# A change to a kernel

A Trainium2 kernel in Tile. Each change is traced through the code before it is run; then its result is given, and at the end why.

## The inputs

From the reference program:

~~~python
kernel_name = 'mk_adj_resnorm_d4_adj_512_c2cbe0'
~~~

The reference program's inputs, by name, type and shape:

~~~text
x: float32 [128, 128, 512]
adj: float32 [128, 128]
L0_gnn_weight: float32 [512, 512]
L0_gnn_bias: float32 [512]
L1_gnn_W: float32 [512, 512]
L1_gnn_a: float32 [1024, 1]
L1_gnn_beta: float32 [1]
L2_gnn_b: float32 [128]
L3_gnn_w_qkv: float32 [512, 1536]
L3_gnn_w_proj: float32 [512, 512]
L3_gnn_b_proj: float32 [512]
L3_gnn_ln_gamma: float32 [512]
L3_gnn_ln_beta: float32 [512]
~~~

## The kernel

This version passes the check below.

~~~python
from contextlib import ExitStack
import concourse.bass as bass
import concourse.tile as tile
from concourse import mybir
from concourse._compat import with_exitstack
from concourse.masks import make_identity
F32 = mybir.dt.float32
AF = mybir.ActivationFunctionType
ALU = mybir.AluOpType
AX = mybir.AxisListType
PSUM = bass.MemoryType.PSUM
ENG = mybir.EngineType
P = 128
D = 512
K = D // P
G = 2
H = 8
HD = D // H
S = 32
Q = P // S
ALPHA = 0.2
EPS = 1e-5
MASKED = -1e30
BUFS = {
    "tr": 3, "mm": 5,
    "x": 16, "yT": 4, "z": 2, "e": 2, "et": 1, "eT": 2, "ex": 2, "xT": 2, "v": 6, "qkT": 3,
    "pr": 2, "pt": 1, "xt": 2, "prT": 2, "oT": 2, "o": 2,
}
TAIL = 8
LATER = 12
MARGIN = 1.0
LAND, ROW_LAND = 2.0, 0.0053
class Event:
    def __init__(self, count=1):
        self.left, self.at, self.chains = count, 0.0, []
class Plan:
    def __init__(self):
        self.free, self.requests = {}, []
        self.slots = {name: [0.0] * n for name, n in BUFS.items()}
        self.next = dict.fromkeys(BUFS, 0)
        self.now = 0.0
    def use(self, engine, work, take=None, late=0.05, urgent=False, follow=False):
        names = take if callable(take) else lambda: (take,) if take else ()
        return engine, work, names, late, 0 if follow else 1 if urgent else 2
    def start(self, chain, rank):
        self.step({"chain": chain, "rank": rank, "ready": self.now}, None)
    def done(self, event, late=0.0):
        event.left -= 1
        event.at = max(event.at, self.now + late)
        if not event.left:
            for r in event.chains:
                r["ready"] = max(r["ready"], event.at)
                self.step(r, None)
    def give(self, slot):
        name, i = slot
        self.slots[name][i] = self.now
    def step(self, r, value):
        for want in iter(lambda: r["chain"].send(value), None):
            if not isinstance(want, Event):
                r["want"] = want
                self.requests.append(r)
                return
            if want.left:
                want.chains.append(r)
                return
            r["ready"], value = max(r["ready"], want.at), None
    def at(self, r):
        engine, _, take, _, order = r["want"]
        early = min(MARGIN, r["ready"] / 20) if engine == "PE" and order else 0.0
        t = max(r["ready"] + early, self.free.get(engine, 0.0))
        names = take()
        for n, name in enumerate(names):
            i = (self.next[name] + names[:n].count(name)) % BUFS[name]
            t = max(t, self.slots[name][i])
        return t
    def run(self):
        while self.requests:
            t, _, _, n = min(
                (self.at(r), r["want"][4], r["rank"], n) for n, r in enumerate(self.requests)
            )
            assert t < float("inf"), "the chains wait for each other"
            r = self.requests.pop(n)
            engine, work, take, late, _ = r["want"]
            self.free[engine] = t + work
            self.now = r["ready"] = t + work + late
            got = []
            for name in take():
                i = self.next[name]
                self.slots[name][i] = float("inf")
                self.next[name] = (i + 1) % BUFS[name]
                got.append((name, i))
            self.step(r, got[0] if len(got) == 1 else got)
@with_exitstack
def gnn_stack_kernel(
    ctx: ExitStack,
    tc: tile.TileContext,
    x: bass.AP,
    adj: bass.AP,
    w0: bass.AP,
    bias0: bass.AP,
    w1: bass.AP,
    a: bass.AP,
    beta1: bass.AP,
    b2: bass.AP,
    w_qkv: bass.AP,
    w_proj: bass.AP,
    b_proj: bass.AP,
    gamma: bass.AP,
    beta3: bass.AP,
    out: bass.AP,
):
    nc = tc.nc
    NB = x.shape[0]
    dram = ctx.enter_context(tc.tile_pool(name="dram", bufs=4, space=bass.MemoryType.DRAM))
    const = ctx.enter_context(tc.tile_pool(name="const", bufs=1))
    work = ctx.enter_context(tc.tile_pool(name="work", bufs=2))
    small = ctx.enter_context(tc.tile_pool(name="small", bufs=12))
    one = ctx.enter_context(tc.tile_pool(name="one", bufs=1))
    ps = ctx.enter_context(tc.tile_pool(name="ps", bufs=1, space=PSUM))
    plan = Plan()
    use, give, done = plan.use, plan.give, plan.done
    def buf(shape, name):
        return work.tile(shape, F32, name=name, bufs=BUFS[name])
    def bank(shape, name):
        return ps.tile(shape, F32, name=name, bufs=BUFS[name])
    def rows(src, n):
        return bass.AP(tensor=src.tensor, offset=src.offset, ap=[[0, P], [1, n]])
    def mean_rstd(src):
        yield use("DVE", 1.03)
        st = small.tile([P, 6], F32, name="st")
        nc.vector.bn_stats(st, src)
        mv = small.tile([P, 2], F32, name="mv")
        nc.vector.bn_aggr(mv, st)
        ve = small.tile([P, 1], F32, name="ve")
        nc.vector.tensor_scalar(ve, mv[:, 1:2], EPS, None, op0=ALU.add)
        yield use("POOL", 0.65, late=0.1, urgent=True)
        rstd = small.tile([P, 1], F32, name="rstd")
        nc.gpsimd.tensor_tensor(rstd, ve, neghalf, op=ALU.pow)
        return mv, rstd
    def layernorm_act(xb):
        mv, rstd = yield from mean_rstd(xb)
        yield use("DVE", 0.21)
        nmr = small.tile([P, 1], F32, name="nmr")
        nc.vector.tensor_scalar(nmr, mv[:, 0:1], rstd, -1.0, op0=ALU.mult, op1=ALU.mult)
        yield use("ACT", 0.81)
        nc.scalar.activation(xb, xb, AF.Identity, bias=nmr, scale=rstd)
    def layernorm_dve(xb):
        mv, rstd = yield from mean_rstd(xb)
        yield use("DVE", 0.67)
        nc.vector.tensor_scalar(xb, xb, mv[:, 0:1], rstd, op0=ALU.subtract, op1=ALU.mult)
    def pool_add(dst, other, event, after=None):
        if after:
            yield after
        yield use("POOL", 1.4)
        nc.gpsimd.tensor_tensor(dst, dst, other, op=ALU.add)
        done(event)
    def product(lhs, rhs):
        p = bank([P, D], "mm")
        for k in range(K):
            nc.tensor.matmul(p, lhs(k), rhs(k), start=(k == 0), stop=(k == K - 1))
        return p
    def mixed(xb, nodes):
        b0, b1 = yield use("PE", 0.91, lambda: ("tr", "yT"), late=0.2)
        p = bank([P, K, P], "tr")
        for k in range(K):
            nc.tensor.matmul(p[:, k, :], xb[:, k * P : (k + 1) * P], nodes, start=True, stop=True)
        yield use("ACT", 0.6, urgent=True)
        yT = buf([P, K, P], "yT")
        nc.scalar.copy(yT, p)
        give(b0)
        return yT, b1
    def to_rows(turned, scratch):
        nc.sync.dma_start(scratch, turned)
    def from_rows(dst, scratch):
        nc.sync.dma_start(dst, scratch.rearrange("(a r) c f -> (r c) a f", a=Q))
    ident = const.tile([P, P], F32, name="ident")
    make_identity(nc, ident)
    neghalf = const.tile([P, 1], F32, name="neghalf")
    nc.gpsimd.memset(neghalf, -0.5)
    adj_sb = const.tile([P, P], F32, name="adj_sb")
    adjT = const.tile([P, P], F32, name="adjT")
    adj_cols = const.tile([P, Q, S], F32, name="adj_cols")
    ident_cols = const.tile([P, Q, S], F32, name="ident_cols")
    maskb = const.tile([P, P], F32, name="maskb")
    beta_id = const.tile([P, P], F32, name="beta_id")
    wa_rows = const.tile([P, 2, D], F32, name="wa_rows")
    beta1_sb = const.tile([P, 1], F32, name="beta1_sb")
    b2_sb = const.tile([P, 1], F32, name="b2_sb")
    w0_sb = const.tile([P, K, D], F32, name="w0_sb")
    w1_sb = const.tile([P, K, D], F32, name="w1_sb")
    wqkv_sb = const.tile([P, K, 3 * D], F32, name="wqkv_sb")
    wproj_sb = const.tile([P, K, D], F32, name="wproj_sb")
    bias0_sb = const.tile([P, D], F32, name="bias0_sb")
    bproj_sb = const.tile([P, D], F32, name="bproj_sb")
    gamma_sb = const.tile([P, D], F32, name="gamma_sb")
    beta3_sb = const.tile([P, D], F32, name="beta3_sb")
    xs, x_slot = {}, {}
    loaded = [Event() for _ in range(NB)]
    adj_in, adj_ready, bias0_in, w1_in = (Event() for _ in range(4))
    w0_chunk = [Event() for _ in range(K)]
    scalars_in, w3_in, wa_ready = (Event() for _ in range(3))
    queue = [LAND]
    def landing(event, rows_of_2k):
        queue[0] = max(queue[0], plan.now + LAND) + rows_of_2k * ROW_LAND
        done(event, queue[0] - plan.now)
    def load(i):
        x_slot[i] = yield use("SP", 0.5, "x")
        xs[i] = buf([P, D], "x")
        nc.sync.dma_start(xs[i], x[i])
        landing(loaded[i], P)
    def matrix(dst, src):
        nc.sync.dma_start(dst, src.rearrange("(k p) o -> p k o", p=P))
    def loads():
        yield use("SP", 0.4)
        nc.sync.dma_start(adj_sb, adj)
        landing(adj_in, P // 4)
        yield from load(0)
        for k in range(K):
            yield use("SP", 0.4)
            nc.sync.dma_start(w0_sb[:, k, :], w0[k * P : (k + 1) * P])
            landing(w0_chunk[k], P)
        yield from load(1)
        yield use("SP", 0.4)
        nc.sync.dma_start(bias0_sb, rows(bias0, D))
        landing(bias0_in, P)
        for i in range(2, 4):
            yield from load(i)
        slot = yield use("SP", 1.0, "pr")
        matrix(w1_sb, w1)
        a_sb = buf([P, H, P], "pr").rearrange("p (s k) f -> p s (k f)", s=2)
        nc.sync.dma_start(a_sb, rows(a, 2 * D).rearrange("p (s f) -> p s f", s=2))
        landing(w1_in, (K + 2) * P)
        plan.start(logit_rows(a_sb, slot), 0)
        for i in range(4, 8):
            yield from load(i)
        yield use("SP", 1.0)
        nc.sync.dma_start(beta1_sb, rows(beta1, 1))
        nc.sync.dma_start(
            b2_sb, bass.AP(tensor=b2.tensor, offset=b2.offset, ap=[[1, P], [1, 1]])
        )
        landing(scalars_in, 2 * P)
        for i in range(8, 12):
            yield from load(i)
        yield use("SP", 2.5)
        for q in range(Q):
            nc.sync.dma_start(
                wqkv_sb[q::Q], w_qkv[q * P : (q + 1) * P].rearrange("(k r) o -> r k o", r=S)
            )
        matrix(wproj_sb, w_proj)
        for dst, src in ((bproj_sb, b_proj), (gamma_sb, gamma), (beta3_sb, beta3)):
            nc.sync.dma_start(dst, rows(src, D))
        landing(w3_in, (4 * K + 3) * P)
        for i in range(12, NB):
            yield from load(i)
    def adjacency():
        b0 = yield use("PE", 2.5, "tr")
        p = bank([P, K, P], "tr")
        for i in range(12):
            nc.tensor.transpose(p[:, i % K, :], ident, ident)
        give(b0)
        yield adj_in
        b0 = yield use("PE", 0.3, "tr", late=0.2, urgent=True)
        p = bank([P, K, P], "tr")
        nc.tensor.transpose(p[:, 0, :], adj_sb, ident)
        yield use("DVE", 0.3)
        nc.vector.tensor_copy(adjT, p[:, 0, :])
        give(b0)
        done(adj_ready)
        yield scalars_in
        yield use("DVE", 1.2)
        nc.vector.tensor_copy(adj_cols, adj_sb.rearrange("p (r c) -> p c r", c=Q))
        nc.vector.tensor_copy(ident_cols, ident.rearrange("p (r c) -> p c r", c=Q))
        nc.vector.tensor_scalar(
            maskb, adj_cols.rearrange("p c r -> p (c r)"), 0.0, MASKED,
            op0=ALU.is_equal, op1=ALU.mult,
        )
        nc.vector.tensor_scalar(
            beta_id, ident_cols.rearrange("p c r -> p (c r)"), beta1_sb, None, op0=ALU.mult
        )
    def logit_rows(a_sb, slot):
        yield w1_in
        wa = const.tile([P, K, 2], F32, name="wa")
        for s in range(2):
            for k in range(K):
                yield use("DVE", 0.8)
                scr = one.tile([P, D], F32, name="scr")
                nc.vector.scalar_tensor_tensor(
                    scr, w1_sb[:, k, :], 1.0, a_sb[:, s, :], op0=ALU.mult, op1=ALU.mult,
                    accum_out=wa[:, k, s : s + 1],
                )
        give(slot)
        for s in range(2):
            b0 = yield use("PE", 0.5, "tr", late=0.2, urgent=True)
            p = bank([P, K, P], "tr")
            for k in range(K):
                nc.tensor.transpose(p[:, k, :], wa[:, k, s : s + 1].to_broadcast([P, P]), ident)
            yield use("DVE", 0.7, urgent=True)
            nc.vector.tensor_copy(wa_rows[:, s, :], p.rearrange("p k f -> p (k f)"))
            give(b0)
        done(wa_ready)
    class Group:
        def __init__(self):
            self.s = small.tile([P, G, 2], F32, name="s")
            self.logits = [Event(2) for _ in range(G // 2)]
            self.attention = [Event() for _ in range(G // 2)]
            self.turned, self.qk = Event(G), Event(K)
            self.rows, self.attended = ([Event() for _ in range(G)] for _ in range(2))
            self.scored = [Event() for _ in range(G)]
            self.heads, self.o, self.prT, self.sc = {}, {}, [], {}
            self.eT, self.xT, self.qkT, self.slot, self.left = {}, None, None, {}, {}
        def read(self, name, of):
            self.left[name] = self.left.get(name, of) - 1
            if not self.left[name]:
                give(self.slot[name])
    groups = {}
    def group(g):
        if g not in groups:
            groups[g] = Group()
            for h in range(G // 2):
                plan.start(attention1(groups[g], h), g * G + 2 * h - (8 if g * G >= NB - 8 else 0))
            for n in range(K):
                plan.start(query_key(groups[g], n // 2 * 2 + K * (n % 2)), g * G + n / K - (8 if g * G >= NB - 8 else 0))
            rank = g * G - (8 if g * G >= NB - 8 else 0)
            if g * G < NB - TAIL:
                plan.start(tiled(groups[g], groups.get(g - 1)), rank)
            else:
                for b in range(G):
                    plan.start(tiled(groups[g], None, (b,)), rank)
            if g * G >= NB - TAIL - G:
                for bs in ((0, 1),) if g * G < NB - G else ((0,), (1,)):
                    plan.start(attend(groups[g], bs), rank)
        return groups[g]
    def attention1(gr, h):
        yield gr.logits[h]
        yield scalars_in
        s = gr.s
        yield use("DVE", 0.2)
        st = small.tile([P, 2, Q, S // Q], F32, name="s2")
        nc.vector.transpose(
            st.rearrange("p i c u -> p i u c"),
            s[:, 2 * h : 2 * h + 2, 1:2, None].to_broadcast([P, 2, S // Q, Q]),
        )
        row = dram.tile([2 * Q, Q, S // Q], F32, name="s_d")
        yield use("SP", 0.5, late=2.0)
        nc.sync.dma_start(
            row.rearrange("j a u -> a j u"), st[::S].rearrange("p i c u -> p (i c) u")
        )
        bz = yield use("SP", 0.5, "z", late=2.2)
        z = buf([P, 2, P], "z")
        nc.sync.dma_start(
            z, row.rearrange("j a u -> (j a u)")[None, :].to_broadcast([P, 2 * P]).rearrange(
                "p (i f) -> p i f", i=2
            ),
        )
        be = yield use("DVE", 2.1, "e", urgent=True)
        nc.vector.tensor_tensor(
            z, z, s[:, 2 * h : 2 * h + 2, 0:1].to_broadcast([P, 2, P]), op=ALU.add
        )
        e = buf([P, 2, P], "e")
        nc.vector.scalar_tensor_tensor(e, z, ALPHA, z, op0=ALU.mult, op1=ALU.max)
        give(bz)
        nc.vector.tensor_tensor(
            e, e, adj_cols.rearrange("p c r -> p (c r)")[:, None, :].to_broadcast([P, 2, P]),
            op=ALU.mult,
        )
        nmx = small.tile([P, 2], F32, name="nmx")
        nc.vector.tensor_reduce(nmx, e, axis=AX.X, op=ALU.max, negate=True)
        yield use("ACT", 1.2)
        sums = small.tile([P, 2], F32, name="sums")
        for i in range(2):
            nc.scalar.activation(
                e[:, i, :], e[:, i, :], AF.Exp, bias=nmx[:, i : i + 1],
                accum_out=sums[:, i : i + 1],
            )
        bt = yield use("DVE", 1.5, "et")
        rs = small.tile([P, 2], F32, name="rs")
        nc.vector.reciprocal(rs, sums)
        et = buf([P, Q, 2, S], "et")
        for i in range(2):
            nc.vector.scalar_tensor_tensor(
                e[:, i, :], e[:, i, :], rs[:, i : i + 1], beta_id, op0=ALU.mult, op1=ALU.add
            )
            nc.vector.transpose(et[:, :, i, :], e[:, i, :].rearrange("p (c r) -> p c r", c=Q))
        give(be)
        scratch = dram.tile([P, Q, 2 * S], F32, name="e_d")
        yield use("SP", 0.5, late=2.0)
        to_rows(et.rearrange("p c i s -> p c (i s)"), scratch)
        give(bt)
        gr.slot[h] = yield use("SP", 0.5, "eT", late=2.6)
        eT = buf([P, Q, 2 * S], "eT")
        from_rows(eT, scratch)
        gr.eT[h] = eT.rearrange("p a (i s) -> p i a s", i=2)
        done(gr.attention[h])
    def query_key(gr, c):
        yield gr.turned
        yield w3_in
        got = yield use("PE", 3.46, lambda: ("mm",) if gr.qkT else ("mm", "qkT"), late=0.2)
        if gr.qkT is None:
            bp, gr.slot["qkT"] = got
            gr.qkT = buf([P, 2 * K, G * P], "qkT")
        else:
            bp = got
        p = bank([P, 2, G * P], "mm")
        for j in range(2):
            for k in range(K):
                nc.tensor.matmul(
                    p[:, j, :], wqkv_sb[:, k, (c + j) * P : (c + j + 1) * P], gr.xT[:, k, :],
                    start=(k == 0), stop=(k == K - 1),
                )
        gr.read("xT", G + K)
        yield use("ACT" if c < K else "DVE", 0.69, urgent=True)
        dst = gr.qkT[:, c : c + 2, :]
        if c < K:
            nc.scalar.mul(dst, p, HD**-0.5)
        else:
            nc.vector.tensor_copy(
                dst.rearrange("p j (b c r) -> p (j b) c r", b=G, c=Q),
                p.rearrange("p j (b r c) -> p (j b) c r", b=G, c=Q),
            )
        give(bp)
        done(gr.qk)
    def tiled(gr, before, bs=range(G)):
        yield gr.qk
        if before:
            for b in range(G):
                yield before.rows[b]
        n = len(bs)
        got = yield use(
            "PE", 0.25 + 0.88 * n + (0.88 * G + 0.15 if before else 0),
            lambda: ("mm", "mm", "pr") * n + ("tr", "oT") * (G if before else 0),
            late=0.0, urgent=True,
        )
        for b in bs:
            ps_b = [bank([P, K, P], "mm") for _ in range(2)]
            nodes = slice(b * P, (b + 1) * P)
            for c in range(K):
                for j in range(2):
                    rws = slice(j * HD, (j + 1) * HD)
                    nc.tensor.matmul(
                        ps_b[j][:, c, :], gr.qkT[rws, c, nodes], gr.qkT[rws, K + c, nodes],
                        start=True, stop=True,
                    )
            gr.read("qkT", G)
            gr.sc[b] = ps_b, got[:3]
            got = got[3:]
        if before:
            attends(before, range(G), got)
        for k, b in enumerate(bs):
            done(gr.scored[b], 0.15 - 0.88 * (n - 1 - k) - (0.88 * G + 0.3 if before else 0.15))
    def attend(gr, bs):
        for b in bs:
            yield gr.rows[b]
        slots = yield use(
            "PE", 0.25 + 0.88 * len(bs), lambda: ("tr", "oT") * len(bs), late=0.0, urgent=True
        )
        attends(gr, bs, slots)
    def attends(gr, bs, slots):
        for n, b in enumerate(bs):
            valued, prT, bt = gr.heads.pop(b)
            p = bank([P, K, P], "tr")
            for c in range(K):
                for j in range(2):
                    nc.tensor.matmul(
                        p[j * HD : (j + 1) * HD, c, :],
                        valued.v[:, (2 * c + j) * HD : (2 * c + j + 1) * HD],
                        prT[:, j * K + c], start=True, stop=True,
                    )
            give(bt)
            give(valued.slot)
            gr.o[b] = p, slots[2 * n], slots[2 * n + 1]
        for b in bs:
            done(gr.attended[b], 0.2)
    def values(i, gr, event):
        b = i % G
        yield gr.turned
        bp = yield use("PE", 3.46, "mm", late=0.2)
        p = product(
            lambda k: gr.xT[:, k, b * P : (b + 1) * P], lambda k: wqkv_sb[:, k, 2 * D :]
        )
        bv = yield use("ACT", 0.6, "v", urgent=True)
        event.v = buf([P, D], "v")
        nc.scalar.copy(event.v, p)
        give(bp)
        gr.read("xT", G + K)
        event.slot = bv
        done(event)
    def features(xt, bt, gr, b):
        scratch = dram.tile([P, Q, P], F32, name="x_d", bufs=8)
        yield use("SP", 0.5, late=2.3)
        to_rows(xt, scratch)
        give(bt)
        got = yield use("SP", 2.0, lambda: () if gr.xT else ("xT",), late=5.0)
        if gr.xT is None:
            gr.slot["xT"] = got
            gr.xT = buf([P, K, G * P], "xT")
        for a in range(Q):
            at = b * P + a * S
            nc.sync.dma_start(
                gr.xT[:, :, at : at + S],
                scratch[a * S : (a + 1) * S].rearrange("r q (k s) -> (r q) k s", k=K),
            )
        done(gr.turned)
    def batch(i):
        g, b = divmod(i, G)
        h = b // 2
        yield loaded[i]
        gr, xb = group(g), xs[i]
        yield adj_ready
        yT, by = yield from mixed(xb, adjT)
        biased = Event()
        plan.start(pool_add(xb, bias0_sb, biased, bias0_in), i)
        yield w0_chunk[1]
        bp = yield use("PE", 3.46, "mm", late=0.2)
        p = product(lambda k: yT[:, k, :], lambda k: w0_sb[:, k, :])
        give(by)
        yield biased
        yield use("DVE", 0.69, urgent=True)
        nc.vector.tensor_tensor(xb, p, xb, op=ALU.add)
        give(bp)
        yield from layernorm_act(xb)
        yield wa_ready
        yield use("DVE", 1.7)
        for j in range(2):
            scr = one.tile([P, D], F32, name="scr")
            nc.vector.scalar_tensor_tensor(
                scr, xb, 1.0, wa_rows[:, j, :], op0=ALU.mult, op1=ALU.mult,
                accum_out=gr.s[:, b, j : j + 1],
            )
        done(gr.logits[h])
        yield gr.attention[h]
        yT, by = yield from mixed(xb, gr.eT[h][:, b % 2])
        gr.read(h, 2)
        bp = yield use("PE", 3.46, "mm", late=0.2)
        p = product(lambda k: yT[:, k, :], lambda k: w1_sb[:, k, :])
        give(by)
        be = yield use("ACT", 0.6, "ex", urgent=True)
        ex = buf([P, D], "ex")
        nc.scalar.activation(ex, p, AF.Exp)
        yield use("DVE", 0.69, urgent=True)
        nc.vector.scalar_tensor_tensor(xb, p, 0.0, xb, op0=ALU.max, op1=ALU.add)
        give(bp)
        yield use("DVE", 0.8)
        nc.vector.scalar_tensor_tensor(xb, ex, 1.0, xb, op0=ALU.min, op1=ALU.add)
        give(be)
        yield from layernorm_act(xb)
        bp = yield use("PE", 0.88, "mm", late=0.2, urgent=True)
        p = bank([P, D], "mm")
        nc.tensor.matmul(p, adjT, xb, start=True, stop=True)
        yield use("DVE", 0.69, urgent=True)
        mx = small.tile([P, 1], F32, name="mx")
        nc.vector.tensor_reduce(mx, p, axis=AX.X, op=ALU.max)
        give(bp)
        yield use("DVE", 0.21)
        nc.vector.tensor_scalar(mx, mx, b2_sb, 0.0, op0=ALU.add, op1=ALU.max)
        yield use("ACT", 0.81)
        nc.scalar.activation(xb, xb, AF.Identity, bias=mx)
        yield from layernorm_dve(xb)
        bt = yield use("DVE", 0.71, "xt")
        xt = buf([P, Q, P], "xt")
        nc.vector.transpose(xt.rearrange("p q f -> p (q f)"), xb)
        plan.start(features(xt, bt, gr, b), i)
        biased = Event()
        plan.start(pool_add(xb, beta3_sb, biased), i)
        valued = Event()
        plan.start(values(i, gr, valued), i + LATER)
        yield gr.scored[b]
        sc, slots = gr.sc.pop(b)
        bpr = slots[2]
        for j in range(2):
            yield use("DVE", 0.69, urgent=True)
            pr = pr if j else buf([P, H, P], "pr")
            nc.vector.tensor_tensor(
                pr[:, j * K : (j + 1) * K], sc[j], maskb[:, None, :].to_broadcast([P, K, P]),
                op=ALU.add,
            )
            give(slots[j])
        yield use("DVE", 1.22)
        nmx = small.tile([P, H], F32, name="nmx3")
        nc.vector.tensor_reduce(nmx, pr, axis=AX.X, op=ALU.max, negate=True)
        sums = small.tile([P, H], F32, name="sums3")
        for j in range(H):
            yield use("ACT", 0.58)
            nc.scalar.activation(
                pr[:, j, :], pr[:, j, :], AF.Exp, bias=nmx[:, j : j + 1],
                accum_out=sums[:, j : j + 1],
            )
        yield use("DVE", 1.5)
        rs = small.tile([P, H], F32, name="rs3")
        nc.vector.reciprocal(rs, sums)
        nc.vector.tensor_tensor(pr, pr, rs[:, :, None].to_broadcast([P, H, P]), op=ALU.mult)
        bt = yield use("DVE", 1.24, "pt")
        pt = buf([P, Q, H, S], "pt")
        nc.vector.transpose(
            pt.rearrange("p c h s -> p h c s"), pr.rearrange("p h (c r) -> p h c r", c=Q)
        )
        give(bpr)
        scratch = dram.tile([P, Q, H * S], F32, name="p_d", bufs=8)
        yield use("SP", 0.5, late=2.8)
        to_rows(pt.rearrange("p c h s -> p c (h s)"), scratch)
        give(bt)
        got = yield use("SP", 0.5, lambda: () if gr.prT else ("prT",) * G, late=4.0)
        gr.prT = gr.prT or got
        bt = gr.prT.pop()
        prT = buf([P, Q, H * S], "prT")
        from_rows(prT, scratch)
        prT = prT.rearrange("p a (h s) -> p h a s", h=H)
        yield valued
        gr.heads[b] = valued, prT, bt
        done(gr.rows[b])
        yield gr.attended[b]
        p, ba, bo = gr.o.pop(b)
        yield use("ACT", 0.6, urgent=True)
        oT = buf([P, K, P], "oT")
        nc.scalar.copy(oT, p)
        give(ba)
        bp = yield use("PE", 3.46, "mm", late=0.2)
        p = product(lambda k: oT[:, k, :], lambda k: wproj_sb[:, k, :])
        give(bo)
        bo = yield use("DVE", 0.69, "o", urgent=True)
        o = buf([P, D], "o")
        nc.vector.tensor_tensor(o, p, bproj_sb, op=ALU.add)
        give(bp)
        yield biased
        added = Event()
        plan.start(pool_add(xb, o, added), i)
        mv, rstd = yield from mean_rstd(o)
        yield added
        yield use("DVE", 1.9)
        t1 = one.tile([P, D], F32, name="t1")
        nc.vector.scalar_tensor_tensor(
            t1, o, mv[:, 0:1], gamma_sb, op0=ALU.subtract, op1=ALU.mult
        )
        nc.vector.scalar_tensor_tensor(xb, t1, rstd, xb, op0=ALU.mult, op1=ALU.add)
        give(bo)
        yield from layernorm_dve(xb)
        yield use("SP", 0.5, late=3.0)
        nc.sync.dma_start(out[i], xb)
        give(x_slot[i])
    with tc.manual_schedule(
        engines={ENG.PE, ENG.DVE, ENG.Activation, ENG.Pool, ENG.SP}
    ):
        plan.start(loads(), 0)
        plan.start(adjacency(), 0)
        for i in range(NB):
            plan.start(batch(i), i if i < NB - 8 else i - 8)
        plan.run()
_INS = [
    "x", "adj", "L0_gnn_weight", "L0_gnn_bias", "L1_gnn_W", "L1_gnn_a", "L1_gnn_beta", "L2_gnn_b",
    "L3_gnn_w_qkv", "L3_gnn_w_proj", "L3_gnn_b_proj", "L3_gnn_ln_gamma", "L3_gnn_ln_beta",
]
def kernel(**inputs):
    import numpy as np
    import concourse.bacc as bacc
    from concourse.bass_utils import run_bass_kernel_spmd
    nc = bacc.Bacc("TRN2", target_bir_lowering=False, num_devices=1)
    arrays, args = {}, []
    for name in _INS:
        arr = np.ascontiguousarray(inputs[name])
        arrays[f"in_{name}"] = arr
        args.append(
            nc.dram_tensor(f"in_{name}", arr.shape, mybir.dt.from_np(arr.dtype), kind="ExternalInput").ap()
        )
    res = nc.dram_tensor("out_0", inputs["x"].shape, F32, kind="ExternalOutput").ap()
    with tile.TileContext(nc) as tc:
        gnn_stack_kernel(tc, *args, res)
    r = run_bass_kernel_spmd(nc, [arrays], core_ids=[0])
    return r.results[0]["out_0"]
~~~

## The check

Each version is built for the chip and then run in the instruction-level simulator with its race detector on. The run must end, and the outputs must be finite and agree with the reference within bounds. A version can fail by a data race, a semaphore race, a deadlock, NaN or inf, wrong values, a read of memory that it has not written, or a refusal by the build. The simulator fills memory that was never written with NaN and refuses most reads of bytes that still belong to an earlier tile. Tile gives a tile its slot at its first write; tiles of one tag take their slots in the order in which the code first writes them, while other ready work may be reordered; a deadlock over slots is found when the kernel is built.

## Change 1, to the kernel above

~~~diff
--- before.py
+++ after.py
@@ -26,6 +26,7 @@
     "x": 16, "yT": 4, "z": 2, "e": 2, "et": 1, "eT": 2, "ex": 2, "xT": 2, "v": 6, "qkT": 3,
     "pr": 2, "pt": 1, "xt": 2, "prT": 2, "oT": 2, "o": 2,
 }
+AHEAD = 8
 TAIL = 8
 LATER = 12
 MARGIN = 1.0
@@ -129,14 +130,32 @@
         yield use("DVE", 1.03)
         st = small.tile([P, 6], F32, name="st")
         nc.vector.bn_stats(st, src)
+        mv, ve = mean_var(st)
+        return mv, (yield from root(ve))
+    def mean_var(st):
         mv = small.tile([P, 2], F32, name="mv")
         nc.vector.bn_aggr(mv, st)
         ve = small.tile([P, 1], F32, name="ve")
         nc.vector.tensor_scalar(ve, mv[:, 1:2], EPS, None, op0=ALU.add)
-        yield use("POOL", 0.65, late=0.1, urgent=True)
+        return mv, ve
+    def root(ve, follow=False):
+        yield use("POOL", 0.65, late=0.1, urgent=True, follow=follow)
         rstd = small.tile([P, 1], F32, name="rstd")
         nc.gpsimd.tensor_tensor(rstd, ve, neghalf, op=ALU.pow)
-        return mv, rstd
+        return rstd
+    def mean_rstd_act(src, total):
+        yield use("DVE", 0.15, follow=True)
+        nm = small.tile([P, 1], F32, name="nm")
+        nc.vector.tensor_scalar(nm, total, -1.0 / D, None, op0=ALU.mult)
+        b = yield use("ACT", 1.0, "yT")
+        square = buf([P, D], "yT")
+        var = small.tile([P, 1], F32, name="var")
+        nc.scalar.activation(square, src, AF.Square, bias=nm, accum_out=var)
+        give(b)
+        yield use("DVE", 0.15, follow=True)
+        ve = small.tile([P, 1], F32, name="ve")
+        nc.vector.tensor_scalar(ve, var, 1.0 / D, EPS, op0=ALU.mult, op1=ALU.add)
+        return nm, (yield from root(ve))
     def layernorm_act(xb):
         mv, rstd = yield from mean_rstd(xb)
         yield use("DVE", 0.21)
@@ -159,14 +178,20 @@
         for k in range(K):
             nc.tensor.matmul(p, lhs(k), rhs(k), start=(k == 0), stop=(k == K - 1))
         return p
-    def mixed(xb, nodes):
+    def mixed(xb, nodes, first=False):
         b0, b1 = yield use("PE", 0.91, lambda: ("tr", "yT"), late=0.2)
         p = bank([P, K, P], "tr")
         for k in range(K):
             nc.tensor.matmul(p[:, k, :], xb[:, k * P : (k + 1) * P], nodes, start=True, stop=True)
-        yield use("ACT", 0.6, urgent=True)
         yT = buf([P, K, P], "yT")
-        nc.scalar.copy(yT, p)
+        if first:
+            yield use("DVE", 0.35, late=0.0)
+            nc.vector.tensor_copy(yT[:, : K // 2], p[:, : K // 2])
+            yield use("ACT", 0.05, urgent=True)
+            nc.scalar.copy(yT[:, K // 2 :], p[:, K // 2 :])
+        else:
+            yield use("ACT", 0.6, urgent=True)
+            nc.scalar.copy(yT, p)
         give(b0)
         return yT, b1
     def to_rows(turned, scratch):
@@ -203,10 +228,10 @@
     def landing(event, rows_of_2k):
         queue[0] = max(queue[0], plan.now + LAND) + rows_of_2k * ROW_LAND
         done(event, queue[0] - plan.now)
-    def load(i):
-        x_slot[i] = yield use("SP", 0.5, "x")
+    def load(i, engine="SP", queue=nc.sync):
+        x_slot[i] = yield use(engine, 0.5, "x")
         xs[i] = buf([P, D], "x")
-        nc.sync.dma_start(xs[i], x[i])
+        queue.dma_start(xs[i], x[i])
         landing(loaded[i], P)
     def matrix(dst, src):
         nc.sync.dma_start(dst, src.rearrange("(k p) o -> p k o", p=P))
@@ -214,7 +239,7 @@
         yield use("SP", 0.4)
         nc.sync.dma_start(adj_sb, adj)
         landing(adj_in, P // 4)
-        yield from load(0)
+        yield from load(0, "ACT", nc.scalar)
         for k in range(K):
             yield use("SP", 0.4)
             nc.sync.dma_start(w0_sb[:, k, :], w0[k * P : (k + 1) * P])
@@ -253,10 +278,12 @@
         for i in range(12, NB):
             yield from load(i)
     def adjacency():
-        b0 = yield use("PE", 2.5, "tr")
+        yield use("DVE", 0.1)
+        nc.vector.memset(maskb, 0.0)
+        b0 = yield use("PE", 2.0, "tr")
         p = bank([P, K, P], "tr")
-        for i in range(12):
-            nc.tensor.transpose(p[:, i % K, :], ident, ident)
+        for i in range(9):
+            nc.tensor.matmul(p[:, i % K, :], maskb, maskb, start=True, stop=True)
         give(b0)
         yield adj_in
         b0 = yield use("PE", 0.3, "tr", late=0.2, urgent=True)
@@ -317,10 +344,10 @@
         if g not in groups:
             groups[g] = Group()
             for h in range(G // 2):
-                plan.start(attention1(groups[g], h), g * G + 2 * h - (8 if g * G >= NB - 8 else 0))
+                plan.start(attention1(groups[g], h), g * G + 2 * h - (AHEAD if g * G >= NB - AHEAD else 0))
             for n in range(K):
-                plan.start(query_key(groups[g], n // 2 * 2 + K * (n % 2)), g * G + n / K - (8 if g * G >= NB - 8 else 0))
-            rank = g * G - (8 if g * G >= NB - 8 else 0)
+                plan.start(query_key(groups[g], n // 2 * 2 + K * (n % 2)), g * G + n / K - (AHEAD if g * G >= NB - AHEAD else 0))
+            rank = g * G - (AHEAD if g * G >= NB - AHEAD else 0)
             if g * G < NB - TAIL:
                 plan.start(tiled(groups[g], groups.get(g - 1)), rank)
             else:
@@ -506,7 +533,7 @@
         yield loaded[i]
         gr, xb = group(g), xs[i]
         yield adj_ready
-        yT, by = yield from mixed(xb, adjT)
+        yT, by = yield from mixed(xb, adjT, i == 0)
         biased = Event()
         plan.start(pool_add(xb, bias0_sb, biased, bias0_in), i)
         yield w0_chunk[1]
@@ -613,16 +640,23 @@
         oT = buf([P, K, P], "oT")
         nc.scalar.copy(oT, p)
         give(ba)
+        yield from (last if i == NB - 1 else late if i >= NB - 4 else usual)(
+            i, xb, oT, bo, biased
+        )
+    def add_rows(xb, o, biased, i):
+        yield biased
+        added = Event()
+        plan.start(pool_add(xb, o, added), i)
+        return added
+    def usual(i, xb, oT, b_oT, biased):
         bp = yield use("PE", 3.46, "mm", late=0.2)
         p = product(lambda k: oT[:, k, :], lambda k: wproj_sb[:, k, :])
-        give(bo)
+        give(b_oT)
         bo = yield use("DVE", 0.69, "o", urgent=True)
         o = buf([P, D], "o")
         nc.vector.tensor_tensor(o, p, bproj_sb, op=ALU.add)
         give(bp)
-        yield biased
-        added = Event()
-        plan.start(pool_add(xb, o, added), i)
+        added = yield from add_rows(xb, o, biased, i)
         mv, rstd = yield from mean_rstd(o)
         yield added
         yield use("DVE", 1.9)
@@ -636,13 +670,108 @@
         yield use("SP", 0.5, late=3.0)
         nc.sync.dma_start(out[i], xb)
         give(x_slot[i])
+    def late(i, xb, oT, b_oT, biased):
+        bp = yield use("PE", 3.46, "mm", late=0.2)
+        p = product(lambda k: oT[:, k, :], lambda k: wproj_sb[:, k, :])
+        give(b_oT)
+        bo = yield use("DVE", 0.77, "o", urgent=True)
+        o = buf([P, D], "o")
+        total = small.tile([P, 2], F32, name="total")
+        nc.vector.scalar_tensor_tensor(
+            o, p, 1.0, bproj_sb, op0=ALU.mult, op1=ALU.add, accum_out=total[:, 0:1]
+        )
+        give(bp)
+        added = yield from add_rows(xb, o, biased, i)
+        nm, rstd = yield from mean_rstd_act(o, total[:, 0:1])
+        b_t1 = yield use("DVE", 0.78, "ex")
+        t1 = buf([P, D], "ex")
+        nc.vector.scalar_tensor_tensor(t1, o, nm, gamma_sb, op0=ALU.add, op1=ALU.mult)
+        give(bo)
+        yield added
+        yield use("DVE", 0.9)
+        nc.vector.scalar_tensor_tensor(
+            xb, t1, rstd, xb, op0=ALU.mult, op1=ALU.add, accum_out=total[:, 1:2]
+        )
+        give(b_t1)
+        nm, rstd = yield from mean_rstd_act(xb, total[:, 1:2])
+        yield use("DVE", 0.21, follow=True)
+        nmr = small.tile([P, 1], F32, name="nmr")
+        nc.vector.tensor_scalar(nmr, nm, rstd, None, op0=ALU.mult)
+        yield use("ACT", 0.81)
+        nc.scalar.activation(xb, xb, AF.Identity, bias=nmr, scale=rstd)
+        yield use("SP", 0.5, late=3.0)
+        nc.sync.dma_start(out[i], xb)
+        give(x_slot[i])
+    def last(i, xb, oT, b_oT, biased):
+        halves = [slice(h * D // 2, (h + 1) * D // 2) for h in range(2)]
+        bp = yield use("PE", 1.73, "mm", late=0.2)
+        p = bank([P, D], "mm")
+        bo = None
+        st = small.tile([P, 2, 6], F32, name="st2")
+        done_half = [Event() for _ in halves]
+        def half(h):
+            for k in range(K):
+                nc.tensor.matmul(
+                    p[:, halves[h]], oT[:, k, :], wproj_sb[:, k, halves[h]],
+                    start=(k == 0), stop=(k == K - 1),
+                )
+        half(0)
+        done(done_half[0])
+        def second():
+            yield use("PE", 1.73, late=0.2, follow=True)
+            half(1)
+            give(b_oT)
+            done(done_half[1], 0.2)
+        plan.start(second(), i)
+        o = None
+        for h in range(2):
+            yield done_half[h]
+            got = yield use("DVE", 0.8, lambda: () if o else ("o",), late=0.0, follow=True)
+            if o is None:
+                bo, o = got, buf([P, D], "o")
+            nc.vector.tensor_tensor(o[:, halves[h]], p[:, halves[h]], bproj_sb[:, halves[h]], op=ALU.add)
+            nc.vector.bn_stats(st[:, h], o[:, halves[h]])
+        give(bp)
+        added = yield from add_rows(xb, o, biased, i)
+        yield use("DVE", 0.35, late=0.0, follow=True)
+        mv, ve = mean_var(st)
+        rooted, rstd = Event(), []
+        def scale():
+            rstd.append((yield from root(ve, follow=True)))
+            done(rooted)
+        plan.start(scale(), i)
+        b_t1 = yield use("DVE", 0.76, "ex", late=0.0, follow=True)
+        t1 = buf([P, D], "ex")
+        nc.vector.scalar_tensor_tensor(
+            t1, o, mv[:, 0:1], gamma_sb, op0=ALU.subtract, op1=ALU.mult
+        )
+        yield rooted
+        yield added
+        yield use("DVE", 1.8, late=0.0, follow=True)
+        nc.vector.scalar_tensor_tensor(xb, t1, rstd.pop(), xb, op0=ALU.mult, op1=ALU.add)
+        give(b_t1)
+        give(bo)
+        st = small.tile([P, 6], F32, name="st")
+        nc.vector.bn_stats(st, xb)
+        mv, ve = mean_var(st)
+        rstd = yield from root(ve, follow=True)
+        for h in range(2):
+            yield use("DVE", 0.3, late=0.0, follow=True)
+            nc.vector.tensor_scalar(
+                xb[:, halves[h]], xb[:, halves[h]], mv[:, 0:1], rstd,
+                op0=ALU.subtract, op1=ALU.mult,
+            )
+            plan.start(store_half(i, xb, halves[h]), i)
+    def store_half(i, xb, columns):
+        yield use("SP", 0.5)
+        nc.sync.dma_start(out[i, :, columns], xb[:, columns])
     with tc.manual_schedule(
         engines={ENG.PE, ENG.DVE, ENG.Activation, ENG.Pool, ENG.SP}
     ):
         plan.start(loads(), 0)
         plan.start(adjacency(), 0)
         for i in range(NB):
-            plan.start(batch(i), i if i < NB - 8 else i - 8)
+            plan.start(batch(i), i if i < NB - AHEAD else i - AHEAD)
         plan.run()
 _INS = [
     "x", "adj", "L0_gnn_weight", "L0_gnn_bias", "L1_gnn_W", "L1_gnn_a", "L1_gnn_beta", "L2_gnn_b",
~~~

### Trace

1. The hunks, in order.
- `AHEAD = 8` replaces the literal 8 in the ranks.
- `mean_rstd` is split into `mean_var` and `root`. New `mean_rstd_act`: small tags "nm", "var", "ve", and a [P, D] tile of tag "yT".
- `mixed(first)`: batch 0 evacuates a "tr" bank half on DVE, half on ACT.
- `load`: x[0] is issued from the ACT queue.
- `adjacency`: memset of `maskb`, 9 warm-up matmuls into a "tr" bank.
- The tail of `batch` becomes `usual`, `late` (NB-4..NB-2) or `last` (NB-1): tags "mm", "o", "ex", "yT", "total", "st2", "st", "nmr"; `store_half` writes `out`.

2. Refactoring. The ranks keep their values. `usual` has the old order: product, bias add, `yield biased`, `pool_add`, statistics. In `load` the parameter `queue` shadows the list, but `landing` is a separate function and reads the outer `queue[0]`. A plain copy issued from ACT is HWDGE and needs no cast, so the x[0] load is legal.

3. Warm-up. `maskb` is zeroed before the matmuls read it. Trips 0..8 write `p[:, 0..3, :]`, 512 B each inside one 2 KiB bank, all `start=True, stop=True`; nothing reads them. The real `maskb` is written later by the `tensor_scalar` in the same chain, on the same tile, so it is ordered after the matmul reads. The scores read `maskb` after `gr.scored`, far behind `scalars_in`. The operands are fp32 SBUF [128,128], the output fp32 PSUM.

4. `mixed(first)`. DVE reads `p[:, 0:2]` (bytes 0..1023), ACT reads `p[:, 2:4]` (bytes 1024..2047) of one bank. Can they collide? The Trainium skill, page "PSUM — Partial Sum Buffer", states that two engines on one bank and quadrant collide even as two readers of disjoint columns. Both halves belong to the single tile from `p = bank([P, K, P], "tr")`, and Tile serialises same-bank accesses of two engines within one tensor. The pair loses overlap but is ordered. All four chunks of `yT` are written before `product` reads them.

5. Slot order of "yT". In `mixed` the plan grants the slot at the PE step and the first write is traced a step or two later; that gap existed already. New is `mean_rstd_act`, which takes "yT" and writes `square` at once. Can the two interleave? `mixed` runs in layers 0 and 1; `square` occurs only in the last layer of batches NB-4..NB-2. A batch's last layer could only meet a `mixed` of another batch. If it did, at most 4 "yT" tiles are live by the plan's count, but the first writes could be traced in another order than the plan's grants. Batch NB-4's last layer lies behind `gr.scored`, the DRAM round trips and the attention, while NB-1 has lower-or-near rank and passes layer 1 much earlier. Groups also couple: NB-4 and NB-3 share `gr.turned`. An overlap is improbable. `square` is 2048 B per partition, equal to [P, K, P], so the slot does not grow.

6. Tag "ex", 2 slots. In layer 1 and in `late`/`last`, the grant and the first write fall in the same step: `b_t1 = yield use("DVE", 0.78, "ex")` then the write of `t1`. Plan order and trace order agree. `give(b_t1)` follows the last read. While holding "ex", `late` waits on `added`, a POOL step with no slot demand, so no cycle forms. `give(bo)` in `late` comes before `yield added`; the `pool_add` read of `o` may be traced after that give. The next "o" tile is a new tile whose slot Tile frees only after all readers of the old one. The Pool add depends only on `o` and earlier `xb` work, but it may sit behind another `root` on the Pool queue. That `root` would need a DVE step queued after the blocked "o" write. This requires the Pool request, ready since before `mean_rstd_act`, to be still unserved after a `root` of the same chain; the DVE 0.15, ACT 1.0, DVE 0.15 steps leave Pool time to start it. A small risk remains.

7. `late` arithmetic. `total[:, 0]` is the row sum of `o = p*1 + bproj`, with op1 add. `nm = -total/512`. `Square(o + nm)` accumulates to `var`; `ve = var/512 + EPS`; `rstd = ve^-0.5`. This is the biased variance `bn_aggr` gives. `t1 = (o + nm)*gamma` equals the old `(o - mean)*gamma`. After `yield added`, `xb = t1*rstd + xb` with sum in `total[:, 1]`. The final step gives `xb*rstd + nm*rstd`, which is the normalised row. `o` is not modified by Square. Each of `total`, `nm`, `var` is written before its read. The accuracy budget of square is 1 ULP by the Trainium skill, page "ScalarE: Activation LUTs".

8. `last`, the matmuls. Half 0 writes columns 0..255, half 1 columns 256..511 of one "mm" bank. `plan.start(second(), i)` posts a PE request; the batch chain passes `done_half[0]` and posts a DVE request at the same ready time, both order 0. Either may be traced first. Does half 1's `start=True` spoil half 0? It clears the written-bits of the bank, not the data, and half 0's four matmuls precede it in PE program order, so its group is closed. Half 1's k=0 overwrites, k=1..3 accumulate on bits it set; the DVE read between changes no bits. The DVE read of `p[:, 0:256]` against the PE write of `p[:, 256:512]` is a same-bank pair inside the one tile `p`, serialised as in step 4.

9. `last`, statistics. `st` is [P, 2, 6]; `bn_stats(st[:, h], ...)` fills 6 values over 256 columns each; `bn_aggr(mv, st)` reads both groups with equal counts. Whether the builder accepts the 3-D input is something the Trainium skill does not say. `lambda: () if o else ("o",)` tests a tile for truth like `gr.xT` does; at h=0 `o` is None when the slot is taken, at h=1 nothing is taken. `rstd.pop()` follows `yield rooted`; the closure's list is appended before `rstd` is rebound. The write of `xb` follows `yield added`. Each `store_half` is traced after its half's `tensor_scalar`, and the two DMAs write disjoint columns of `out[i]`. The missing `give(x_slot[i])` is on the final batch, with no load left.

10. Space. New small tags at 12 buffers: "nm", "var", "total", "st2", 32 to 64 B each, about 2 KiB per partition. No work tag and no PSUM tag grows (3 + 5 banks). Existing use: const about 64 KiB, work 32+8+2+2+1+2+4+16+12+24+8+4+4+8+4+4 = 135 KiB, `one` 4 KiB, small 14 tags × 12 × 32 B = 5376 B. The work term for "xT" is 4096 B × 2 = 8 KiB, not 16, so work is 127 KiB. Const in bytes: six [P,P]-sized tiles and ident 3584, wa_rows 4096, weights 49152, rows 8192, scalars about 130: 65154. Total about 65154 + 130048 + 4096 + 5376 + 2304 = 206978 B, under about 212,800.

11. Weighing. No certain fault was found. Possible ones: a race report on the same-bank pairs, a slot deadlock from the early `give(bo)` or "yT", a refusal of the 3-D `bn_aggr`. The riskiest access is the DVE read of `p[:, halves[0]]` beside half 1's matmuls, closed by `p = bank([P, D], "mm")` being one tile. The forecast is a pass.

Verdict before the run: it passes the check (chance of passing: 70 in 100).

### Result

The version passed the check.

## Why change 1 passed

A near version deadlocked:

~~~text
DeadlockException: Deadlock detected!
Tile t1_25309 (needed by I-25310, InstTensorScalarPtr from kernel.py::744) is waiting for a slot of tag 't1' (without tag= or offset=, a tile's tag is its name) of pool 'one' (bufs=1); all of that tag's slots are held by t1_25299.
If the tiles on a line above must be live at the same time, raise bufs= for their tag or give some of them another tag.
  line 791, in kernel: with tile.TileContext(nc) as tc:
~~~

From that version to this one:

~~~diff
--- before.py
+++ after.py
@@ -684,6 +684,6 @@
         added = yield from add_rows(xb, o, biased, i)
         nm, rstd = yield from mean_rstd_act(o, total[:, 0:1])
-        yield use("DVE", 0.78)
-        t1 = one.tile([P, D], F32, name="t1")
+        b_t1 = yield use("DVE", 0.78, "ex")
+        t1 = buf([P, D], "ex")
         nc.vector.scalar_tensor_tensor(t1, o, nm, gamma_sb, op0=ALU.add, op1=ALU.mult)
         give(bo)
@@ -693,4 +693,5 @@
             xb, t1, rstd, xb, op0=ALU.mult, op1=ALU.add, accum_out=total[:, 1:2]
         )
+        give(b_t1)
         nm, rstd = yield from mean_rstd_act(xb, total[:, 1:2])
         yield use("DVE", 0.21, follow=True)
@@ -740,6 +741,6 @@
             done(rooted)
         plan.start(scale(), i)
-        yield use("DVE", 0.76, late=0.0, follow=True)
-        t1 = one.tile([P, D], F32, name="t1")
+        b_t1 = yield use("DVE", 0.76, "ex", late=0.0, follow=True)
+        t1 = buf([P, D], "ex")
         nc.vector.scalar_tensor_tensor(
             t1, o, mv[:, 0:1], gamma_sb, op0=ALU.subtract, op1=ALU.mult
@@ -749,4 +750,5 @@
         yield use("DVE", 1.8, late=0.0, follow=True)
         nc.vector.scalar_tensor_tensor(xb, t1, rstd.pop(), xb, op0=ALU.mult, op1=ALU.add)
+        give(b_t1)
         give(bo)
         st = small.tile([P, 6], F32, name="st")
~~~

The riskiest place is the lifetime of `t1`. In `usual`, `one.tile(..., name="t1")` with `bufs=1` is safe because its write and its one read stand in the same plan step, so no other chain is traced between them. `late` puts `yield added` between the write and the read, and `last` puts `yield rooted` and `yield added` there.

The near version kept the one-slot tag, which the plan does not count. The message shows `t1_25309`, the write in `last`, waiting for the slot held by `t1_25299`. The holder is likely a `late` batch's tile, and its reader is likely queued on DVE behind I-25310 under `manual_schedule`; the message names neither. A tile keeps its slot until its readers have run, so neither side can move. Tile finds this while building, so no program results.

The rule comes from the message: tiles that are live together need more slots or another tag. This version takes `t1 = buf([P, D], "ex")` under `b_t1 = yield use("DVE", 0.78, "ex")`, and likewise in `last`. `give(b_t1)` follows the read. By the code of `Plan.run`, a granted slot stays at `inf` until it is given back. A new "ex" write is therefore traced only after the reader of that slot's earlier tile, and at most 2 such tiles are live, matching `"ex": 2`.

The trace in hindsight. Step 6 decided it: the "ex" grant and first write share a step, and `give(b_t1)` follows the last read.

Step 10 is false at "14 tags × 12 × 32 B = 5376 B". Tag "s2" is 256 B, which gives 13 × 32 × 12 + 256 × 12 = 8064 B. The new tags take 1920 B, not 2304. The total is about 209280 B rather than 206978, still under about 212,800.

Steps 5 and 6 guessed at plan timing, and step 9 left the 3-D `bn_aggr` open. The result settles these: the build accepted it, and neither "yT" nor the early `give(bo)` deadlocked. The same-bank pairs raised no race in the simulator; the check does not run them on a chip.

To carry over. When a change puts a `yield` between a tile's write and its last read in a kernel ordered by such a plan, check that the tag is one the plan grants and gives back after that read, or that it has as many slots as tiles that can be live at once. A `bufs=1` tag outside the plan is safe while no other tile of that tag is written between the write and the last read, as when they share one step.
